# A change to a kernel

A Trainium2 kernel in Tile for eight cores. Each change is traced through the code before it is run; then its result is given, and at the end why.

## The inputs

From the reference program:

~~~python
kernel_name = 'mk_adaln_d1_jaxref_r8_a552fe'
~~~

The reference program's inputs, by name, type and shape, before any split over the cores:

~~~text
L0_attn_x: bfloat16 [2, 1024, 128]
L0_attn_w_dw: bfloat16 [128, 3]
L0_attn_w_pw: bfloat16 [128, 128]
L0_attn_w_qkv: bfloat16 [384, 128]
L0_attn_w_o: bfloat16 [128, 128]
L0_attn_w_gate: bfloat16 [128, 128]
L0_attn_b_gate: bfloat16 [128]
L0_attn_ln_g: bfloat16 [128]
L0_attn_ln_b: bfloat16 [128]
L0_attn_w_moe_gate: bfloat16 [4, 128]
L0_attn_w1: bfloat16 [4, 512, 128]
L0_attn_b1: bfloat16 [4, 512]
L0_attn_w2: bfloat16 [4, 128, 512]
L0_attn_b2: bfloat16 [4, 128]
L0_ffn_wg: bfloat16 [128, 8]
L0_ffn_w_gate: bfloat16 [8, 128, 512]
L0_ffn_w_down: bfloat16 [8, 512, 128]
L0_c: bfloat16 [2, 128]
L0_wmod: bfloat16 [128, 768]
~~~

## The kernel

This version passes the check below.

~~~python
import numpy as np
import concourse.bass as bass
from concourse import mybir
ACT = mybir.ActivationFunctionType
ALU = mybir.AluOpType
AX = mybir.AxisListType
BF = mybir.dt.bfloat16
F32 = mybir.dt.float32
def input_shard_spec():
    return {
        "L0_attn_x": ("core_a", None, None),
        "L0_c": ("core_a", None),
    }
def bc(ap, axis, n):
    shape = list(ap.shape)
    assert shape[axis] == 1
    shape[axis] = n
    return ap.broadcast_to(shape)
def _const_tables():
    import ml_dtypes
    ident = np.eye(128, dtype=np.float32)
    p = np.arange(128)
    s = p % 64
    cmask = (s[:, None] <= np.arange(64)[None, :]).astype(np.float32)
    ltri = (p[:, None] < p[None, :]).astype(np.float32)
    bd = (p[:, None] // 8 == np.arange(16)[None, :]).astype(np.float32)
    m4 = (((p % 32) // 8)[:, None] == np.arange(4)[None, :]).astype(np.float32)
    ca = np.concatenate([ident, cmask, bd, m4], axis=1).astype(ml_dtypes.bfloat16)
    ind = np.zeros((4, 2, 2, 128), np.float32)
    for e in range(4):
        ind[e, e // 2, e % 2, :] = 1.0
    ind = ind.reshape(4, 512).astype(ml_dtypes.bfloat16)
    inv = 1.0 / 10000.0 ** (np.arange(0, 8, 2, dtype=np.float32) / 8)
    th = np.arange(1024, dtype=np.float32)[:, None] * inv[None, :]
    cos = np.cos(th).astype(np.float32)
    sin = np.sin(th).astype(np.float32)
    fi = (p % 8) // 2
    rope = np.zeros((4, 128, 2, 256), np.float32)
    for q in range(4):
        rope[q, :, 0, :] = cos[q * 256:(q + 1) * 256].T[fi]
        rope[q, :, 1, :] = sin[q * 256:(q + 1) * 256].T[fi]
    pc = np.zeros((8, 128, 52), np.float32)
    for c in range(8):
        for r in range(8):
            pc[c, :, r] = float(r // 4 == c // 4 and r < c)
            pc[c, :, 8 + r] = float(r < c)
        pc[c, :, 16] = float(c % 4 != 0)
        pc[c, :, 17] = float(c % 4 == 0)
        tab = np.zeros((128, 2, 2, 4, 2), np.float32)
        for n in range(2):
            t = (c % 4) * 256 + n * 128 + p
            tab[:, n, 0] = cos[t][:, :, None]
            tab[:, n, 1] = sin[t][:, :, None]
        pc[c, :, 20:52] = tab.reshape(128, 32)
    return ca, ltri.astype(ml_dtypes.bfloat16), ind, rope, pc
def kernel(tc, ins, outs):
    nc = tc.nc
    V, S, G, PE, SP = nc.vector, nc.scalar, nc.gpsimd, nc.tensor, nc.sync
    out = outs[0]
    RG = [list(range(8))]
    ca_np, lt_np, ind_np, rope_np, pc_np = _const_tables()
    ca_d = nc.inline_tensor(ca_np, name="ca_tab")
    lt_d = nc.inline_tensor(lt_np, name="lt_tab")
    ind_d = nc.inline_tensor(ind_np, name="ind_tab")
    rope_d = nc.inline_tensor(rope_np, name="rope_tab")
    pc_d = nc.inline_tensor(pc_np, name="pc_tab")
    x_d = ins["L0_attn_x"]
    pid = SP.partition_id()
    q = pid % 4
    with tc.sbuf_pool(name="sb", bufs=1) as sb, tc.psum_pool(name="ps", bufs=1) as ps, tc.manual_schedule():
        cnt = [0]
        def T(shape, dt=BF, name=None, bufs=1, tag=None):
            cnt[0] += 1
            return sb.tile(shape, dt, name=name or f"t{cnt[0]}", tag=tag or name or f"t{cnt[0]}", bufs=bufs)
        def SM(name, dt=F32):
            return ps.tile([128, 512 if dt == F32 else 1024], dt, name=name, tag="sm", bufs=4)
        def BIG(name, n=1024, dt=F32):
            return ps.tile([128, n], dt, name=name, tag="big", bufs=2)
        epst = T([128, 1], F32, "epst")
        V.memset(epst[:], 1e-5)
        xt = T([128, 2, 128], BF, "xt")
        SP.dma_start(out=xt[:], in_=x_d[0, bass.ds(q * 256, 256), :].rearrange("(n p) d -> p n d", p=128))
        xh = T([3, 128], BF, "xh")
        SP.dma_start(out=xh[:], in_=x_d[0, bass.ds((q * 256 + 1021) % 1024, 3), :])
        pc = T([128, 52], F32, "pct")
        SP.dma_start(out=pc[:], in_=pc_d[bass.ds(pid, 1), :, :].rearrange("o p f -> (o p) f"))
        ropek = pc[:, 20:52].rearrange("p (n c f) -> p n c f", n=2, c=2)
        rope = T([128, 2, 256], F32, "rope")
        SP.dma_start(out=rope[:], in_=rope_d[bass.ds(q, 1), :, :, :].rearrange("o p a t -> (o p) a t"))
        ccol = T([128, 1], BF, "ccol")
        S.dma_start(out=ccol[:], in_=ins["L0_c"][:, :].rearrange("o d -> d o"))
        wmod = T([128, 768], BF, "wmod")
        S.dma_start(out=wmod[:, 0:256], in_=ins["L0_wmod"][:, 0:256])
        cb = T([128, 212], BF, "cb")
        S.dma_start(out=cb[:], in_=ca_d[:, :])
        ident = cb[:, 0:128]
        cmask = cb[:, 128:192]
        bdm = cb[:, 192:208]
        wdw = T([128, 3], BF, "wdw")
        S.dma_start(out=wdw[:], in_=ins["L0_attn_w_dw"][:, :])
        wpw = T([128, 128], BF, "wpw")
        G.dma_start(out=wpw[:], in_=ins["L0_attn_w_pw"][:, :])
        wqkv = T([128, 3, 128], BF, "wqkv")
        G.dma_start(out=wqkv[:], in_=ins["L0_attn_w_qkv"][:, :].rearrange("(j p) d -> p j d", p=128))
        wog = T([128, 2, 128], BF, "wog")
        G.dma_start(out=wog[:, 1, :], in_=ins["L0_attn_w_gate"][:, :])
        G.dma_start(out=wog[:, 0, :], in_=ins["L0_attn_w_o"][:, :])
        G.dma_start(out=wmod[:, 256:768], in_=ins["L0_wmod"][:, 256:768])
        bz = T([128, 640], BF, "bz")
        V.memset(bz[:], 0.0)
        b1s = T([128, 512], BF, "b1s")
        V.memset(b1s[:], 0.0)
        ind = T([128, 512], BF, "ind")
        V.memset(ind[:], 0.0)
        nhalf = T([128, 2], F32, "nhalf")
        V.memset(nhalf[:], -0.5)
        ones = T([128, 128], BF, "ones")
        V.memset(ones[:], 1.0)
        vaug = T([128, 2, 16, 9], BF, "vaug")
        V.memset(vaug[:], 1.0)
        dmy = T([128, 1], F32, "dmy")
        S.activation(dmy[:], epst[:], ACT.Exp)
        SP.dma_start(out=bz[0:1, 0:128], in_=ins["L0_attn_b_gate"][:].unsqueeze(0))
        SP.dma_start(out=bz[0:1, 128:640], in_=ins["L0_attn_b2"][:, :].rearrange("e d -> (e d)").unsqueeze(0))
        SP.dma_start(out=b1s[0:4, :], in_=ins["L0_attn_b1"][:, :])
        SP.dma_start(out=ind[0:4, :], in_=ind_d[:, :])
        gbc = T([128, 2], BF, "gbc")
        SP.dma_start(out=gbc[:, 0:1], in_=ins["L0_attn_ln_g"][:].unsqueeze(1))
        SP.dma_start(out=gbc[:, 1:2], in_=ins["L0_attn_ln_b"][:].unsqueeze(1))
        wmg = T([128, 4], BF, "wmg")
        SP.dma_start(out=wmg[:], in_=ins["L0_attn_w_moe_gate"][:, :].rearrange("e d -> d e"), allow_slow_non_contiguous=True)
        wgr = T([128, 8], BF, "wgr")
        SP.dma_start(out=wgr[:], in_=ins["L0_ffn_wg"][:, :])
        ltri = T([128, 128], BF, "ltri")
        SP.dma_start(out=ltri[:], in_=lt_d[:, :])
        def fill(t_, k, n=212):
            for _ in range(k):
                PE.matmul(t_[:, 0:n], ident, cb[:, 0:n], start=True, stop=True)
        st1 = T([128, 3, 6], F32, "st1")
        mv1 = T([128, 3, 2], F32, "mv1")
        ve1 = T([128, 3], F32, "ve1")
        rs1 = T([128, 3], F32, "rs1")
        for n in range(2):
            V.bn_stats(st1[:, n, :], xt[:, n, :])
        for n in range(2):
            V.bn_aggr(mv1[:, n, :], st1[:, n, :])
        V.tensor_scalar(ve1[:, 0:2], mv1[:, 0:2, 1], 1e-5, None, ALU.add)
        G.tensor_tensor(rs1[:, 0:2], ve1[:, 0:2], nhalf[:], ALU.pow)
        V.bn_stats(st1[0:3, 2, :], xh[:])
        V.bn_aggr(mv1[0:3, 2, :], st1[0:3, 2, :])
        V.tensor_scalar(ve1[0:3, 2:3], mv1[0:3, 2, 1:2], 1e-5, None, ALU.add)
        G.tensor_tensor(rs1[0:3, 2:3], ve1[0:3, 2:3], nhalf[0:3, 0:1], ALU.pow)
        w1 = T([128, 4, 4, 128], BF, "w1")
        G.dma_start(out=w1[:], in_=ins["L0_attn_w1"][:, :, :].rearrange("e (p j) d -> p e j d", j=4))
        w2 = T([128, 4, 512], BF, "w2")
        G.dma_start(out=w2[:], in_=ins["L0_attn_w2"][:, :, :].rearrange("e d f -> d e f"))
        wdwf = T([128, 3], F32, "wdwf")
        V.tensor_copy(wdwf[:], wdw[:])
        cex = T([128, 1], F32, "cex")
        S.activation(cex[:], ccol[:], ACT.Tanh, scale=0.5)
        tp0 = SM("tp0", BF)
        tp = SM("tpw", BF)
        wsrc = [wpw[:], wqkv[:, 0, :], wqkv[:, 1, :], wqkv[:, 2, :], wog[:, 1, :], wog[:, 0, :]]
        def wtp(i):
            PE.transpose((tp if i else tp0)[:, i * 128:(i + 1) * 128], wsrc[i], ident)
        wtp(0)
        V.tensor_scalar(cex[:], cex[:], 0.5, 0.5, ALU.mult, ALU.add)
        sc = T([128, 1], BF, "sc")
        V.tensor_tensor(sc[:], cex[:], ccol[:], ALU.mult)
        scb = T([128, 128], BF, "scb")
        V.tensor_copy(scb[:], bc(sc[:], 1, 128))
        mcp = SM("mcp")
        fill(mcp, 10)
        for j in (0, 1):
            PE.matmul(mcp[:, j:j + 1], wmod[:, j * 128:(j + 1) * 128], sc[:], start=True, stop=True)
        for i in range(1, 6):
            wtp(i)
        mrow = SM("mrow")
        PE.matmul(mrow[:, 0:256], scb[:], wmod[:, 0:256], start=True, stop=True)
        for i, j in enumerate((3, 4, 2, 5)):
            PE.matmul(mrow[:, 256 + i:257 + i], wmod[:, j * 128:(j + 1) * 128], sc[:], start=True, stop=True)
        xn = T([128, 2, 128], BF, "xn")
        for n in range(2):
            V.tensor_scalar(xn[:, n, :], xt[:, n, :], mv1[:, n, 0:1], rs1[:, n:n + 1], ALU.subtract, ALU.mult)
        modc = T([128, 4], F32, "modc")
        V.tensor_copy(modc[:, 0:1], mcp[:, 0:1])
        V.tensor_scalar(modc[:, 1:2], mcp[:, 1:2], 1.0, None, ALU.add)
        xnh = T([3, 128], BF, "xnh")
        V.tensor_scalar(xnh[:], xh[:], mv1[0:3, 2, 0:1], rs1[0:3, 2:3], ALU.subtract, ALU.mult)
        modh = T([128, 2], F32, "modh")
        V.tensor_scalar(modh[:], modc[:, 0:2], pc[:, 16:17], None, ALU.mult)
        pwk = T([128, 3, 128], BF, "pwk")
        for k in range(3):
            S.activation(pwk[:, k, :], tp0[:, 0:128], ACT.Copy, scale=wdwf[:, k:k + 1])
        WR = T([128, 6, 128], BF, "WR")
        qk = tp[:, 128:384].rearrange("p (a e) -> p a e", a=2)
        rotv = WR[:, 0:4, :].rearrange("p (a b) (e two) -> p a b e two", b=2, two=2)
        S.copy(WR[:, 0:4, :].rearrange("p (a b) e -> p a b e", b=2)[:, :, 0, :], qk)
        qk2 = qk.rearrange("p a (e two) -> p a e two", two=2)
        S.activation(rotv[:, :, 1, :, 0], qk2[:, :, :, 1], ACT.Copy, scale=-1.0)
        S.copy(rotv[:, :, 1, :, 1], qk2[:, :, :, 0])
        S.copy(WR[:, 4:6, :], tp[:, 384:640].rearrange("p (a e) -> p a e", a=2))
        rows = T([128, 2, 128], F32, "rows")
        S.copy(rows[:], mrow[:, 0:256].rearrange("p (a x) -> p a x", a=2))
        id32 = T([128, 128], F32, "id32")
        G.tensor_copy(id32[:], ident)
        ones32 = T([128, 128], F32, "ones32")
        G.memset(ones32[:], 1.0)
        tx = SM("tx", BF)
        for n in range(2):
            PE.transpose(tx[:, 128 * n:128 * n + 128], xn[:, n, :], ident)
        txh = SM("txh", BF)
        PE.transpose(txh[:, 0:3], xnh[:], ident[0:3, 0:3])
        hT = T([128, 260], BF, "hT")
        h32 = T([128, 260], F32, "h32")
        V.tensor_scalar(hT[:, 3:259], tx[:, 0:256], modc[:, 1:2], modc[:, 0:1], ALU.mult, ALU.add)
        V.tensor_scalar(hT[:, 0:3], txh[:, 0:3], modh[:, 1:2], modh[:, 0:1], ALU.mult, ALU.add)
        S.activation(h32[:, 3:259], tx[:, 0:256], ACT.Identity, scale=modc[:, 1:2], bias=modc[:, 0:1])
        V.tensor_scalar(h32[:, 0:3], txh[:, 0:3], modh[:, 1:2], modh[:, 0:1], ALU.mult, ALU.add)
        wgn = T([128, 128], BF, "wgn")
        S.activation(wgn[:], tp[:, 512:640], ACT.Copy, scale=-1.0)
        wo = T([128, 128], BF, "wo")
        S.activation(wo[:], tp[:, 640:768], ACT.Copy, scale=0.5)
        x1p = SM("x1p")
        for k in range(3):
            PE.matmul(x1p[:, 0:257], pwk[:, k, :], hT[:, k:k + 257], start=(k == 0), stop=(k == 2))
        V.tensor_copy(modc[:, 2:3], mrow[:, 256:257])
        V.tensor_scalar(modc[:, 3:4], mrow[:, 257:258], 1.0, None, ALU.add)
        gcs = T([128, 2], F32, "gcs")
        V.tensor_copy(gcs[:], mrow[:, 258:260])
        gca = T([128, 2], F32, "gca")
        V.scalar_tensor_tensor(gca[:], gcs[:], -1.0, gcs[:], ALU.mult, ALU.max)
        V.tensor_scalar(gcs[:], gcs[:], 0.0, 2.0, ALU.is_ge, ALU.mult)
        V.tensor_scalar(gca[:], gca[:], 0.25, None, ALU.max)
        V.scalar_tensor_tensor(gcs[:], gcs[:], -1.0, gca[:], ALU.add, ALU.mult)
        m4 = T([128, 4], F32, "m4")
        V.tensor_copy(m4[:], cb[:, 208:212])
        x1T = T([128, 258], BF, "x1T")
        V.tensor_tensor(x1T[:, 0:257], x1p[:, 0:257], h32[:, 2:259], ALU.add)
        V.scalar_tensor_tensor(x1T[:, 0:1], x1T[:, 1:2], pc[:, 17:18], x1T[:, 0:1], ALU.mult, ALU.add)
        kp = BIG("kp", 512)
        qp = BIG("qp", 512)
        vp = SM("vp")
        fill(kp, 3)
        xs = [x1T[:, 1 + 128 * n:129 + 128 * n] for n in range(2)]
        for n in range(2):
            PE.matmul(kp[:, n * 256:n * 256 + 256], xs[n], WR[:, 2:4, :].rearrange("p a e -> p (a e)"), start=True, stop=True)
        for n in range(2):
            PE.matmul(vp[:, n * 128:n * 128 + 128], xs[n], WR[:, 4, :], start=True, stop=True)
        for a in range(2):
            PE.matmul(qp[:, a * 256:256 + a * 256], WR[:, a, :], x1T[:, 1:257], start=True, stop=True)
        nmr = T([128, 2], F32, "nmr")
        G.tensor_tensor(nmr[:], mv1[:, 0:2, 0], rs1[:, 0:2], ALU.mult)
        G.tensor_scalar(nmr[:], nmr[:], -1.0, None, ALU.mult)
        htok = T([128, 2, 128], F32, "htok")
        for n in range(2):
            G.tensor_scalar(htok[:, n, :], xt[:, n, :], rs1[:, n:n + 1], nmr[:, n:n + 1], ALU.mult, ALU.add)
        G.tensor_scalar(rows[:, 1, :], rows[:, 1, :], 1.0, None, ALU.add)
        G.tensor_tensor(htok[:], htok[:], bc(rows[:, 1:2, :], 1, 2), ALU.mult)
        G.tensor_tensor(htok[:], htok[:], bc(rows[:, 0:1, :], 1, 2), ALU.add)
        xp = SM("xp")
        for n in range(2):
            for k in range(3):
                PE.matmul(xp[:, n * 128:128 + n * 128], hT[:, 128 * n + 1 + k:128 * n + 129 + k], pwk[:, k, :],
                          start=(n == 0 and k == 0), stop=False, skip_group_check=True)
        dg = T([128, 2, 128], F32, "dg")
        for i in range(2):
            S.activation(dg[:, i, :], ident, ACT.Copy, scale=gcs[:, i:i + 1])
        grp = SM("grp")
        PE.matmul(grp[:, 0:256], ones32[:], dg[:].rearrange("p a e -> p (a e)"), start=True, stop=True)
        x1t = T([128, 2, 128], F32, "x1t")
        kv_ = kp[:, 0:512].rearrange("p (n x) -> p n x", n=2)
        rab = T([128, 2, 2, 128], BF, "rab")
        for c in range(2):
            V.tensor_tensor(rab[:, c].rearrange("p n (h f) -> p n h f", f=8), kv_[:, :, c * 128:(c + 1) * 128].rearrange("p n (h f) -> p n h f", f=8),
                            bc(ropek[:, :, c, :].unsqueeze(2), 2, 16), ALU.mult)
        kr = T([128, 2, 128], BF, "kr")
        V.tensor_tensor(kr[:], rab[:, 0], rab[:, 1], ALU.add)
        ke = T([128, 2, 128], BF, "ke")
        S.copy(vaug[:, :, :, 0:8], vp[:, 0:256].rearrange("p (n h m) -> p n h m", n=2, m=8))
        S.activation(ke[:], kr[:], ACT.Exp)
        kl = T([128, 2, 128], BF, "kl")
        V.tensor_scalar(kl[:], kr[:], 0.0, None, ALU.max)
        ktok = T([128, 2, 128], BF, "ktok")
        V.scalar_tensor_tensor(ktok[:], ke[:], 1.0, kl[:], ALU.min, ALU.add)
        va = [vaug[:, n, :, :].rearrange("p h m -> p (h m)") for n in range(2)]
        stp = SM("stp")
        for n in range(2):
            PE.matmul(stp[:, 0:144], ktok[:, n, :], va[n], start=(n == 0), stop=(n == 1))
        tk = SM("tk", BF)
        for n in range(2):
            PE.transpose(tk[:, n * 128:(n + 1) * 128], ktok[:, n, :], ident)
        s3p = BIG("s3p", 512)
        PE.matmul(s3p[:, 0:144], ktok[:, 0, :], va[0], start=True, stop=True)
        for n in range(2):
            PE.matmul(s3p[:, 144 + n * 144:288 + n * 144], ktok[0:64, n, :], vaug[0:64, n, :, :].rearrange("p h m -> p (h m)"), start=True, stop=True)
        for n in range(2):
            PE.matmul(xp[:, n * 128:128 + n * 128], id32[:], htok[:, n, :], start=False, stop=True, skip_group_check=True)
        gab = T([128, 2, 128], F32, "gab")
        S.copy(gab[:], grp[:, 0:256].rearrange("p (a e) -> p a e", a=2))
        kT = T([128, 256], BF, "kT")
        S.copy(kT[:], tk[:, 0:256])
        gp = BIG("gp", 512)
        for n in range(2):
            o = gp[:, n * 128:128 + n * 128]
            PE.matmul(o, xs[n], WR[:, 5, :], start=True, stop=False)
            PE.matmul(o, x1T[:, 128 * n:128 + 128 * n], wgn[:], start=False, stop=False)
            PE.matmul(o, ones[:], bz[:, 0:128], start=False, stop=True)
        w1T = T([128, 16, 128], BF, "w1T")
        w2T = T([128, 16, 128], BF, "w2T")
        w2v = w2[:].rearrange("d e (p j) -> d e j p", j=4)
        def wtr(get, hh, t_):
            for i in range(8):
                PE.transpose(t_[:, i * 128:(i + 1) * 128], get(2 * hh + i // 4, i % 4), ident)
        def wev(dst, hh, t_):
            S.copy(dst[:, 8 * hh:8 * hh + 8, :], t_[:].rearrange("p (a e) -> p a e", a=8))
        qab = T([128, 2, 256], BF, "qab")
        V.tensor_tensor(qab[:], qp[:, 0:512].rearrange("p (a t) -> p a t", a=2), rope[:], ALU.mult)
        stm = T([128, 16, 9], F32, "stm")
        V.tensor_tensor(stm[:], stp[:, 0:144].rearrange("p (h m) -> p h m", h=16), bc(bdm.unsqueeze(2), 2, 9), ALU.mult)
        qr = T([128, 256], BF, "qr")
        V.tensor_tensor(qr[:], qab[:, 0], qab[:, 1], ALU.add)
        loc = T([128, 9], F32, "loc")
        V.tensor_reduce(loc[:], stm[:].rearrange("p h m -> p m h"), AX.X, ALU.add)
        ev = T([128, 8, 9], F32, "ev")
        with tc.collective(replica_groups=RG, shared_outs=[ev[:]], sems=1) as cc:
            (r,) = cc.sems
            inc = cc.remote_dma_broadcast_einops(ev[:], loc[:], remote_sem=r, repeat="R p f -> S p R f")
            cc.wait_inc(r, inc, acquire=[ev[:]])
        fup = T([128, 8, 512], BF, "fup")
        fdn = T([128, 8, 4, 128], BF, "fdn")
        V.memset(fdn[0:1, 0, 0, 0:1], 0.0)
        V.memset(fdn[0:1, 4, 0, 0:1], 0.0)
        V.memset(fup[0:1, 0, 0:1], 0.0)
        V.memset(fup[0:1, 4, 0:1], 0.0)
        for hh in range(2):
            SP.dma_start(out=fdn[:, 4 * hh:4 * hh + 4], in_=ins["L0_ffn_w_down"][4 * hh:4 * hh + 4, :, :].rearrange("e (p j) d -> p e j d", j=4))
        for hh in range(2):
            SP.dma_start(out=fup[:, 4 * hh:4 * hh + 4], in_=ins["L0_ffn_w_gate"][4 * hh:4 * hh + 4, :, :].rearrange("e d f -> d e f"))
        gbf = T([128, 2], F32, "gbf")
        G.tensor_copy(gbf[:], gbc[:])
        pmk = T([128, 8, 128], BF, "pmk")
        qx = T([128, 256], BF, "qx")
        S.activation(qx[:], qr[:], ACT.Exp)
        s3c = T([128, 432], BF, "s3c")
        S.copy(s3c[:], s3p[:, 0:432])
        s3 = T([128, 3, 144], BF, "pst")
        G.tensor_tensor(s3[:].rearrange("p a (h m) -> p a h m", m=9), s3c[:].rearrange("p (a h m) -> p a h m", a=3, m=9),
                        bc(bc(bdm.unsqueeze(1).unsqueeze(3), 1, 3), 3, 9), ALU.mult)
        S.copy(x1t[:], xp[:, 0:256].rearrange("p (n d) -> p n d", n=2))
        G.tensor_tensor(bz[0:1, 128:640].rearrange("p (e d) -> p e d", e=4), bz[0:1, 128:640].rearrange("p (e d) -> p e d", e=4), bc(gab[0:1, 0:1, :], 1, 4), ALU.mult)
        ql = T([128, 256], BF, "ql")
        V.tensor_scalar(ql[:], qr[:], 0.0, None, ALU.max)
        V.tensor_scalar(w2[:], w2[:], gcs[:, 0:1], None, ALU.mult)
        qT = T([128, 256], BF, "qT")
        V.scalar_tensor_tensor(qT[:], qx[:], 1.0, ql[:], ALU.min, ALU.add)
        qe = T([128, 4, 256], BF, "qe")
        for j in range(4):
            if j < 3:
                V.tensor_scalar(qe[:, j, :], qT[:], m4[:, j:j + 1], None, ALU.mult)
            else:
                S.activation(qe[:, j, :], qT[:], ACT.Copy, scale=m4[:, j:j + 1])
        gt = T([128, 2, 128], F32, "gt")
        S.activation(gt[:], gp[:, 0:256].rearrange("p (n d) -> p n d", n=2), ACT.Tanh, scale=0.5)
        scp = []
        for g in range(4):
            sp_ = SM(f"sc{g}")
            scp.append(sp_)
            if g == 0:
                fill(sp_, 3)
            for n in range(2):
                for hf in range(2):
                    c0 = n * 128 + hf * 64
                    PE.matmul(sp_[64 * hf:64 * hf + 64, n * 256:(n + 1) * 256],
                              kT[32 * g:32 * g + 32, c0:c0 + 64], qe[32 * g:32 * g + 32, :, c0:c0 + 64],
                              start=True, stop=True)
        pm = T([128, 8, 9], F32, "pm")
        V.tensor_tensor(pm[:], ev[:], bc(pc[:, 0:8].unsqueeze(2), 2, 9), ALU.mult)
        pr = T([128, 9], F32, "pr")
        V.tensor_reduce(pr[:], pm[:].rearrange("p r m -> p m r"), AX.X, ALU.add)
        pbd = T([128, 16, 9], BF, "pbd")
        V.tensor_tensor(pbd[:], bc(bdm.unsqueeze(2), 2, 9), bc(pr[:].unsqueeze(1), 1, 16), ALU.mult)
        sco = []
        for g in range(4):
            s_ = T([128, 2, 4, 64], BF, f"s{g}")
            sv = s_[:].rearrange("p n h t -> p (n h) t")
            if g < 1:
                V.tensor_tensor(sv, scp[g][:].rearrange("p (a t) -> p a t", t=64), bc(cmask.unsqueeze(1), 1, 8), ALU.mult)
            else:
                su = T([128, 8, 64], BF, f"su{g}")
                S.copy(su[:], scp[g][:].rearrange("p (a t) -> p a t", t=64))
                V.tensor_tensor(sv, su[:], bc(cmask.unsqueeze(1), 1, 8), ALU.mult)
            sco.append(s_)
        R2 = range(2)
        ups, hids, dns = {}, {}, {}
        def bias(u):
            L, n, pr_ = u
            if u == F10:
                ups[u] = [SM(f"up010{i}") for i in R2]
                for i in R2:
                    for j in range(4):
                        PE.matmul(ups[u][i][:, j * 128:(j + 1) * 128], b1s[:].rearrange("e (p j) -> e j p", j=4)[:, j, :],
                                  ind[:, i * 128:(i + 1) * 128], start=(j == 0), stop=False, skip_group_check=True)
                return
            if u not in ups:
                ups[u] = BIG(f"up{L}{n}{pr_}")
            if L == 0:
                for j in range(4):
                    PE.matmul(ups[u][:, j * 256:(j + 1) * 256], b1s[:].rearrange("e (p j) -> e j p", j=4)[:, j, :],
                              ind[:, pr_ * 256:(pr_ + 1) * 256], start=(j % 2 == 0), stop=False, skip_group_check=True)
        F00, F01, F10, F11 = [(0, n, p_) for n in R2 for p_ in R2]
        M = {(n, p_): (1, n, p_) for n in R2 for p_ in range(4)}
        nump = BIG("nump")
        for n in range(2):
            PE.matmul(nump[:, n * 512:n * 512 + 144], qT[:, n * 128:(n + 1) * 128], pbd[:].rearrange("p h m -> p (h m)"), start=True, stop=False, skip_group_check=True)
        PE.matmul(nump[:, 512:656], qT[:, 128:256], s3[:, 0, :], start=False, stop=False, skip_group_check=True)
        for n in range(2):
            PE.matmul(nump[64:128, n * 512:n * 512 + 144], qT[:, n * 128 + 64:n * 128 + 128], s3[:, 1 + n, :], start=False, stop=False, skip_group_check=True)
        def intra(g):
            for pair in (((0, 0), (1, 1)), ((1, 0), (0, 1))):
                for h in range(4 * g, 4 * g + 4):
                    for n, hf in pair:
                        PE.matmul(nump[64 * hf:64 * hf + 64, n * 512 + h * 9:n * 512 + h * 9 + 9],
                                  sco[g][64 * hf:64 * hf + 64, n, h % 4, :],
                                  vaug[64 * hf:64 * hf + 64, n, h, :], start=False, stop=(g == 3), skip_group_check=True)
        ups[F00] = BIG("up000")
        tw = []
        fill(ups[F00], 1)
        intra(0)
        tw.append(SM("tw10", BF))
        wtr(lambda e, j: w1[:, e, j, :], 0, tw[0])
        wev(w1T, 0, tw[0])
        intra(1)
        intra(2)
        intra(3)
        tw.append(SM("tw11", BF))
        wtr(lambda e, j: w1[:, e, j, :], 1, tw[1])
        wev(w1T, 1, tw[1])
        nv = nump[:].rearrange("p (n x) -> p n x", n=2)[:, :, 0:144].rearrange("p n (h m) -> p n h m", m=9)
        den = T([128, 2, 16], F32, "den")
        at = T([128, 2, 128], BF, "at")
        atT = T([128, 2, 128], BF, "atT")
        x2 = T([128, 2, 128], F32, "x2")
        st2 = T([128, 2, 6], F32, "st2")
        mv2 = T([128, 2, 2], F32, "mv2")
        rs2 = T([128, 2], F32, "rs2")
        xn2 = T([128, 2, 128], F32, "xn2")
        h1T = T([128, 2, 128], BF, "h1T")
        for n in R2:
            V.tensor_scalar(den[:, n, :], nv[:, n, :, 8], 1e-6, None, ALU.add)
        for n in R2:
            V.reciprocal(den[:, n, :], den[:, n, :])
        for n in R2:
            V.tensor_tensor(at[:, n, :].rearrange("p (h m) -> p h m", m=8), nv[:, n, :, 0:8], bc(den[:, n, :].unsqueeze(2), 2, 8), ALU.mult)
        def gfold(e):
            G.tensor_tensor(fdn[:, e], fdn[:, e], bc(gab[:, 1:2, :], 1, 4), ALU.mult)
        for e in (0, 1, 2, 3, 4):
            gfold(e)
        ta = [SM(f"ta{n}", BF) for n in R2]
        ao = []
        for n in R2:
            PE.transpose(ta[n][:, 0:128], at[:, n, :], ident)
        tw.append(SM("tw20", BF))
        for i in range(4):
            PE.transpose(tw[2][:, i * 128:(i + 1) * 128], w2v[:, i // 4, i % 4, :], ident)
        for n in R2:
            V.tensor_copy(atT[:, n, :], ta[n][:, 0:128])
        for n in R2:
            ao.append(SM(f"ao{n}"))
            PE.matmul(ao[n][:, 0:128], atT[:, n, :], wo[:], start=True, stop=True)
        for i in range(4, 8):
            PE.transpose(tw[2][:, i * 128:(i + 1) * 128], w2v[:, i // 4, i % 4, :], ident)
        wev(w2T, 0, tw[2])
        tw.append(SM("tw21", BF))
        wtr(lambda e, j: w2v[:, e, j, :], 1, tw[3])
        wev(w2T, 1, tw[3])
        S.activation(dmy[:], epst[:], ACT.Silu)
        for n in R2:
            V.scalar_tensor_tensor(x2[:, n, :], gt[:, n, :], 1.0, ao[n][:, 0:128], ALU.add, ALU.mult)
        for n in R2:
            V.tensor_tensor(x2[:, n, :], x2[:, n, :], x1t[:, n, :], ALU.add)
        for n in R2:
            V.bn_stats(st2[:, n, :], x2[:, n, :])
        ve2 = T([128, 2], F32, "ve2")
        for n in R2:
            V.bn_aggr(mv2[:, n, :], st2[:, n, :])
            V.tensor_scalar(ve2[:, n:n + 1], mv2[:, n, 1:2], 1e-5, None, ALU.add)
            G.tensor_tensor(rs2[:, n:n + 1], ve2[:, n:n + 1], nhalf[:, 0:1], ALU.pow)
        xb = T([128, 2, 128], F32, "xb")
        G.tensor_tensor(xb[:], x2[:], bc(gab[:, 0:1, :], 1, 2), ALU.mult)
        G.tensor_tensor(xb[:], xb[:], xt[:], ALU.add)
        for e in (5, 6, 7):
            gfold(e)
        io = T([128, 8], F32, "io")
        G.iota(io[:], [[1, 8]], base=0, channel_multiplier=0, allow_small_or_imprecise_dtypes=True)
        wgf = T([128, 8], F32, "wgf")
        G.tensor_copy(wgf[:], wgr[:])
        G.tensor_copy(pmk[:], bc(pc[:, 8:16].unsqueeze(2), 2, 128))
        def up(u):
            L, n, pr_ = u
            for j in range(4):
                for i in R2:
                    e = pr_ * 2 + i
                    o = ups[u][i][:, j * 128:j * 128 + 128] if u == F10 else ups[u][:, j * 256 + i * 128:j * 256 + i * 128 + 128]
                    if L == 0:
                        PE.matmul(o, w1T[:, e * 4 + j, :], h1T[:, n, :], start=False, stop=True, skip_group_check=True)
                    else:
                        PE.matmul(o, fup[:, e, :].rearrange("d (p j) -> d j p", j=4)[:, j, :], h2T[:, n, :], start=True, stop=True)
        def act(u):
            L, n, pr_ = u
            hids[u] = T([128, 4, 2, 128], BF, f"hid{L}{n}{pr_}", bufs=5, tag="hid")
            if u == F10:
                for i in R2:
                    S.activation(hids[u][:, :, i, :], ups[u][i][:].rearrange("p (j t) -> p j t", j=4), ACT.Silu)
                return
            S.activation(hids[u][:].rearrange("p j i t -> p (j i t)"), ups[u][:], ACT.Gelu if L else ACT.Silu)
        def down(u):
            L, n, pr_ = u
            if L == 1 and n == 0 and pr_ % 2 == 1:
                t_, off = dns[(L, n, pr_ - 1)][0], 256
            else:
                t_, off = SM(f"dn{L}{n}{pr_}"), 0
            dns[u] = (t_, off)
            if L == 0:
                PE.matmul(t_[:, off:off + 256], ones[:], bz[:, 128 + pr_ * 256:384 + pr_ * 256], start=True, stop=False, skip_group_check=True)
            for i in R2:
                e = pr_ * 2 + i
                for j in range(4):
                    PE.matmul(t_[:, off + i * 128:off + i * 128 + 128], hids[u][:, j, i, :], w2T[:, e * 4 + j, :] if L == 0 else fdn[:, e, j, :],
                              start=(L == 1 and j == 0), stop=(j == 3), skip_group_check=(L == 0))
        def dn(L, n, e):
            t_, off = dns[(L, n, e // 2)]
            return t_[:, off + (e % 2) * 128:off + (e % 2) * 128 + 128]
        mx = T([128, 2], F32, "mx")
        lg = T([128, 2, 4], F32, "lg")
        tg = T([128, 2, 4], F32, "tg")
        gw = T([128, 2, 4], F32, "gw")
        bias(F00)
        bias(F01)
        lgt = SM("lgt")
        def warm(t_, k):
            for _ in range(k):
                PE.matmul(t_[:, 0:512], ident, w1T[:, 0:4, :].rearrange("p a e -> p (a e)"), start=True, stop=True)
        warm(lgt, 3)
        t2 = [lgt[:, 128 * n:128 * n + 128] for n in R2]
        for n in R2:
            V.tensor_scalar(xn2[:, n, :], x2[:, n, :], mv2[:, n, 0:1], rs2[:, n:n + 1], ALU.subtract, ALU.mult)
        for n in R2:
            PE.transpose(t2[n], xn2[:, n, :], id32[:])
        for n in R2:
            V.tensor_scalar(h1T[:, n, :], t2[n], gbf[:, 0:1], gbf[:, 1:2], ALU.mult, ALU.add)
        lgq = SM("lgq")
        lgp = [lgq[:, 4 * n:4 + 4 * n] for n in R2]
        def weave(*lists):
            lists = [list(l) for l in lists]
            while any(lists):
                for l in lists:
                    if l:
                        l.pop(0)()
        def gate_in(n):
            return [lambda: V.tensor_reduce(mx[:, n:n + 1], lgp[n], AX.X, ALU.max),
                    lambda: V.tensor_scalar(lg[:, n, :], lgp[n], mx[:, n:n + 1], None, ALU.subtract)]
        def gate_tanh(n):
            S.activation(tg[:, n, :], lg[:, n, :], ACT.Tanh, scale=0.5)
        def gate_out(n):
            return [lambda: V.tensor_scalar(lg[:, n, :], tg[:, n, :], -1.0, 1.0, ALU.mult, ALU.add),
                    lambda: V.reciprocal(lg[:, n, :], lg[:, n, :]),
                    lambda: V.scalar_tensor_tensor(lg[:, n, :], tg[:, n, :], 1.0, lg[:, n, :], ALU.add, ALU.mult),
                    lambda: V.tensor_reduce(mx[:, n:n + 1], lg[:, n, :], AX.X, ALU.add),
                    lambda: V.reciprocal(mx[:, n:n + 1], mx[:, n:n + 1]),
                    lambda: V.tensor_scalar(gw[:, n, :], lg[:, n, :], mx[:, n:n + 1], None, ALU.mult)]
        up(F00)
        act(F00)
        for n in R2:
            PE.matmul(lgp[n], h1T[:, n, :], wmg[:], start=True, stop=True)
        weave(gate_in(0), gate_in(1))
        gate_tanh(0)
        gate_tanh(1)
        up(F01)
        act(F01)
        weave(gate_out(0), gate_out(1))
        bias(F10)
        up(F10)
        act(F10)
        down(F00)
        down(F01)
        bias(F11)
        up(F11)
        act(F11)
        dmy2 = T([128, 1], F32, "dmy2")
        S.activation(dmy2[:], epst[:], ACT.Gelu)
        down(F10)
        down(F11)
        acc1 = [xb[:, n, :] for n in R2]
        xr = T([128, 2, 128], F32, "xr")
        st3 = T([128, 2, 6], F32, "st3")
        mv3 = T([128, 2, 2], F32, "mv3")
        rs3 = T([128, 2], F32, "rs3")
        xn3 = T([128, 2, 128], F32, "xn3")
        h2T = T([128, 2, 128], BF, "h2T")
        h2f = T([128, 2, 128], F32, "h2f")
        m8 = T([128, 2, 8], F32, "m8")
        i8 = T([128, 2, 8], mybir.dt.uint32, "i8")
        i8f = T([128, 2, 2], F32, "i8f")
        mk = T([128, 2, 2, 8], BF, "mk")
        def ffn1_acc(n, pr_):
            for e in (2 * pr_, 2 * pr_ + 1):
                if e == 3:
                    na = xr[:, n, :]
                else:
                    na = T([128, 128], F32, f"a{n}{e}", bufs=4, tag="acc")[:]
                V.scalar_tensor_tensor(na, dn(0, n, e), gw[:, n, e:e + 1], acc1[n], ALU.mult, ALU.add)
                acc1[n] = na
        ve3 = T([128, 2], F32, "ve3")
        def ln3a(n):
            V.bn_stats(st3[:, n, :], xr[:, n, :])
            V.bn_aggr(mv3[:, n, :], st3[:, n, :])
            V.tensor_scalar(ve3[:, n:n + 1], mv3[:, n, 1:2], 1e-5, None, ALU.add)
            G.tensor_tensor(rs3[:, n:n + 1], ve3[:, n:n + 1], nhalf[:, 0:1], ALU.pow)
        def ln3b(n):
            V.tensor_scalar(xn3[:, n, :], xr[:, n, :], mv3[:, n, 0:1], rs3[:, n:n + 1], ALU.subtract, ALU.mult)
        t3 = {}
        def h2(n):
            t3[n] = SM(f"t3{n}")
            PE.transpose(t3[n][:, 0:128], xn3[:, n, :], id32[:])
            if n == 0:
                S.activation(h2T[:, n, :], t3[n][:, 0:128], ACT.Identity, scale=modc[:, 3:4], bias=modc[:, 2:3])
                S.activation(h2f[:, n, :], t3[n][:, 0:128], ACT.Identity, scale=modc[:, 3:4], bias=modc[:, 2:3])
            else:
                V.tensor_scalar(h2f[:, n, :], t3[n][:, 0:128], modc[:, 3:4], modc[:, 2:3], ALU.mult, ALU.add)
                V.tensor_copy(h2T[:, n, :], h2f[:, n, :])
        def logits(n):
            PE.matmul(t3[n][:, 128:136], h2f[:, n, :], wgf[:], start=True, stop=True)
        def route(n):
            return [lambda: V.max(m8[:, n, :], t3[n][:, 128:136]),
                    lambda: V.max_index(i8[:, n, :], m8[:, n, :], t3[n][:, 128:136]),
                    lambda: V.tensor_copy(i8f[:, n, :], i8[:, n, 0:2]),
                    lambda: V.tensor_tensor(mk[:, n], bc(io[:].unsqueeze(1), 1, 2), bc(i8f[:, n, :].unsqueeze(2), 2, 8), ALU.is_equal)]
        mkv = mk[:].rearrange("p n c e -> p n (c e)")
        ld = T([128, 2, 8], F32, "ld")
        tt = T([128, 2, 8], F32, "tt")
        ta1 = T([128, 2, 8], F32, "ta1")
        pe_ = T([128, 2, 8], F32, "pe_")
        ssum = T([128, 2], F32, "ssum")
        p12 = T([128, 2], F32, "p12")
        g12 = T([128, 2, 2], F32, "g12")
        wm = T([128, 2, 2, 8], F32, "wm")
        def gates_ld(n):
            return [lambda: V.tensor_tensor(ld[:, n, :], m8[:, n, :], bc(m8[:, n, 0:1], 1, 8), ALU.subtract)]
        def gates_tanh(n):
            S.activation(tt[:, n, :], ld[:, n, :], ACT.Tanh, scale=0.5)
        def gates(n):
            return [lambda: V.tensor_scalar(ta1[:, n, :], tt[:, n, :], -1.0, 1.0, ALU.mult, ALU.add),
                    lambda: V.reciprocal(ta1[:, n, :], ta1[:, n, :]),
                    lambda: V.scalar_tensor_tensor(pe_[:, n, :], tt[:, n, :], 1.0, ta1[:, n, :], ALU.add, ALU.mult),
                    lambda: V.tensor_reduce(ssum[:, n:n + 1], pe_[:, n, :], AX.X, ALU.add),
                    lambda: V.tensor_scalar(p12[:, n:n + 1], pe_[:, n, 1:2], 1.0, None, ALU.add),
                    lambda: V.scalar_tensor_tensor(p12[:, n:n + 1], ssum[:, n:n + 1], 1e-9, p12[:, n:n + 1], ALU.mult, ALU.max),
                    lambda: V.reciprocal(g12[:, n, 0:1], p12[:, n:n + 1]),
                    lambda: V.tensor_tensor(g12[:, n, 1:2], g12[:, n, 0:1], pe_[:, n, 1:2], ALU.mult),
                    lambda: V.tensor_tensor(wm[:, n], mk[:, n], bc(g12[:, n, :].unsqueeze(2), 2, 8), ALU.mult)]
        bias(M[0, 0])
        warm(ups[M[0, 0]], 2)
        ffn1_acc(0, 0)
        ffn1_acc(0, 1)
        ln3a(0)
        ffn1_acc(1, 0)
        ln3b(0)
        ffn1_acc(1, 1)
        h2(0)
        ln3a(1)
        up(M[0, 0])
        act(M[0, 0])
        logits(0)
        bias(M[0, 1])
        up(M[0, 1])
        act(M[0, 1])
        ln3b(1)
        r0 = route(0)
        weave(r0[:2], gates_ld(0))
        h2(1)
        weave(r0[2:])
        bias(M[0, 2])
        up(M[0, 2])
        gates_tanh(0)
        act(M[0, 2])
        logits(1)
        r1, ga0, ga1 = route(1), gates(0), gates(1)
        cs = T([128, 16], BF, "cs")
        cs_op = [lambda: V.tensor_tensor(cs[:], mkv[:, 0, :], mkv[:, 1, :], ALU.add)]
        weave(r1[:1] + gates_ld(1) + r1[1:] + cs_op, ga0[:5])
        gates_tanh(1)
        down(M[0, 0])
        ec = T([128, 8, 16], BF, "ec")
        with tc.collective(replica_groups=RG, shared_outs=[ec[:]], sems=1) as cc:
            (r,) = cc.sems
            inc = cc.remote_dma_broadcast_einops(ec[:], cs[:], remote_sem=r, repeat="R p f -> S p R f")
            cc.wait_inc(r, inc, acquire=[ec[:]])
        weave(ga0[5:], ga1)
        bias(M[0, 3])
        up(M[0, 3])
        act(M[0, 3])
        down(M[0, 1])
        bias(M[1, 0])
        up(M[1, 0])
        act(M[1, 0])
        cp = SM("cp")
        PE.matmul(cp[:, 0:32], ltri[:], mk[:].rearrange("p n c e -> p (n c e)"), start=True, stop=False, skip_group_check=True)
        PE.matmul(cp[:, 16:32], ones[:], mkv[:, 0, :], start=False, stop=False, skip_group_check=True)
        cpv = cp[:, 0:32].rearrange("p (n f) -> p n f", n=2)
        for r_ in range(8):
            PE.matmul(cpv, pmk[:, r_, :], bc(ec[:, r_:r_ + 1, :], 1, 2), start=False, stop=False, skip_group_check=True)
        for r_ in range(8):
            PE.matmul(cpv[:, :, 8:16], ones[:], bc(ec[:, r_:r_ + 1, 0:8], 1, 2), start=False, stop=(r_ == 7), skip_group_check=True)
        wk_ = T([128, 2, 2, 8], F32, "wk_")
        V.scalar_tensor_tensor(wk_[:].rearrange("p n c e -> p (n c e)"), cp[:, 0:32], 512.0, wm[:].rearrange("p n c e -> p (n c e)"), ALU.is_lt, ALU.mult)
        we = T([128, 2, 8], F32, "we")
        V.tensor_tensor(we[:], wk_[:, :, 0, :], wk_[:, :, 1, :], ALU.add)
        fin = T([128, 2, 128], BF, "fin")
        every = [T([32, 8, 512], BF, f"every{n}") for n in R2]
        orow = out[:, :, :].flatten().rearrange("(r n p f) -> n p r f", r=8, n=2, p=32)
        def send(n):
            with tc.collective(replica_groups=RG, shared_outs=[every[n][:]], sems=1) as cc:
                (r,) = cc.sems
                inc = cc.remote_dma_broadcast_einops(every[n][:], fin[:, n, :], remote_sem=r, repeat="R (p k) d -> S p R (k d)", sizes={"k": 4})
                cc.wait_inc(r, inc, acquire=[every[n][:]])
            SP.dma_start(out=orow[n], in_=every[n][:])
        def macc(n, e, src, dst=None):
            if dst is None:
                dst = T([128, 128], F32, f"m{n}{e}", bufs=6, tag="macc")[:]
            if src is None:
                V.tensor_scalar(dst, dn(1, n, e), we[:, n, e:e + 1], None, ALU.mult)
            else:
                V.scalar_tensor_tensor(dst, dn(1, n, e), we[:, n, e:e + 1], src, ALU.mult, ALU.add)
            return dst
        hl = []
        def last_up(e):
            ul = BIG(f"ul{e}", 512)
            for j in range(4):
                PE.matmul(ul[:, j * 128:j * 128 + 128], fup[:, e, :].rearrange("d (p j) -> d j p", j=4)[:, j, :], h2T[:, 1, :], start=True, stop=True)
            hl.append(T([128, 4, 128], BF, f"hl{e}"))
            S.activation(hl[-1][:].rearrange("p j t -> p (j t)"), ul[:], ACT.Gelu)
        down(M[0, 2])
        bias(M[1, 1])
        up(M[1, 1])
        act(M[1, 1])
        down(M[0, 3])
        bias(M[1, 2])
        up(M[1, 2])
        act(M[1, 2])
        down(M[1, 0])
        a, b = xr[:, 0, :], None
        for e in range(0, 8, 2):
            a = macc(0, e, a)
            b = macc(0, e + 1, b)
        V.tensor_tensor(fin[:, 0, :], a, b, ALU.add)
        send(0)
        last_up(6)
        down(M[1, 1])
        last_up(7)
        down(M[1, 2])
        lasts = []
        c, d = xr[:, 1, :], None
        for e in (0, 2, 4):
            c = macc(1, e, c)
            d = macc(1, e + 1, d)
        for i in R2:
            dl = SM(f"dl{i}")
            for j in range(4):
                PE.matmul(dl[:, 0:128], hl[i][:, j, :], fdn[:, 6 + i, j, :], start=(j == 0), stop=(j == 3))
            lasts.append(dl)
        dns[(1, 1, 3)] = (lasts[0], 0)
        c = macc(1, 6, c)
        dns[(1, 1, 3)] = (lasts[1], -128)
        d = macc(1, 7, d)
        V.tensor_tensor(fin[:, 1, :], c, d, ALU.add)
        send(1)
~~~

## The check

Each version is built for the chip and then run in the instruction-level simulator with its race detector on. The run must end, and the outputs must be finite and agree with the reference within bounds. A version can fail by a data race, a semaphore race, a deadlock, NaN or inf, wrong values, a read of memory that it has not written, or a refusal by the build. The simulator fills memory that was never written with NaN and refuses most reads of bytes that still belong to an earlier tile. Tile gives a tile its slot at its first write; tiles of one tag take their slots in the order in which the code first writes them, while other ready work may be reordered; a deadlock over slots is found when the kernel is built. The race detector takes semaphore waits and drains, with what follows from them, as order. Queue order serves between TensorE's matmuls and transposes, except in the row-tile case below; on another engine it does not order a compute instruction's write after an earlier compute instruction's read, whatever the distance. It also counts as data races, when nothing orders them, two engines on one PSUM bank and 32-partition quadrant, reads included; two matmuls from different row tiles of one tiling mode into one bank and quadrant; and two Pool instructions in which different Q7 cores both read or both write the same 16 partitions, the cores being counted from each operand's start partition. A wait on an engine's compute instruction covers its earlier compute instructions. Most reads of SBUF or PSUM bytes last written under another tensor's name are refused, padding included.

## Change 1, to the kernel above

~~~diff
--- before.py
+++ after.py
@@ -402,6 +402,9 @@
                         PE.matmul(ups[u][i][:, j * 128:(j + 1) * 128], b1s[:].rearrange("e (p j) -> e j p", j=4)[:, j, :],
                                   ind[:, i * 128:(i + 1) * 128], start=(j == 0), stop=False, skip_group_check=True)
                 return
+            if u in SPLIT:
+                ups[u] = [SM(f"up{L}{n}{pr_}{i}") for i in R2]
+                return
             if u not in ups:
                 ups[u] = BIG(f"up{L}{n}{pr_}")
             if L == 0:
@@ -410,6 +413,7 @@
                               ind[:, pr_ * 256:(pr_ + 1) * 256], start=(j % 2 == 0), stop=False, skip_group_check=True)
         F00, F01, F10, F11 = [(0, n, p_) for n in R2 for p_ in R2]
         M = {(n, p_): (1, n, p_) for n in R2 for p_ in range(4)}
+        SPLIT = (F10, M[0, 2])
         nump = BIG("nump")
         for n in range(2):
             PE.matmul(nump[:, n * 512:n * 512 + 144], qT[:, n * 128:(n + 1) * 128], pbd[:].rearrange("p h m -> p (h m)"), start=True, stop=False, skip_group_check=True)
@@ -501,17 +505,19 @@
             for j in range(4):
                 for i in R2:
                     e = pr_ * 2 + i
-                    o = ups[u][i][:, j * 128:j * 128 + 128] if u == F10 else ups[u][:, j * 256 + i * 128:j * 256 + i * 128 + 128]
+                    o = ups[u][i][:, j * 128:j * 128 + 128] if u in SPLIT else ups[u][:, j * 256 + i * 128:j * 256 + i * 128 + 128]
                     if L == 0:
                         PE.matmul(o, w1T[:, e * 4 + j, :], h1T[:, n, :], start=False, stop=True, skip_group_check=True)
                     else:
                         PE.matmul(o, fup[:, e, :].rearrange("d (p j) -> d j p", j=4)[:, j, :], h2T[:, n, :], start=True, stop=True)
-        def act(u):
+        def act(u, mid=lambda: None):
             L, n, pr_ = u
             hids[u] = T([128, 4, 2, 128], BF, f"hid{L}{n}{pr_}", bufs=5, tag="hid")
-            if u == F10:
+            if u in SPLIT:
                 for i in R2:
-                    S.activation(hids[u][:, :, i, :], ups[u][i][:].rearrange("p (j t) -> p j t", j=4), ACT.Silu)
+                    S.activation(hids[u][:, :, i, :], ups[u][i][:].rearrange("p (j t) -> p j t", j=4), ACT.Gelu if L else ACT.Silu)
+                    if i == 0:
+                        mid()
                 return
             S.activation(hids[u][:].rearrange("p j i t -> p (j i t)"), ups[u][:], ACT.Gelu if L else ACT.Silu)
         def down(u):
@@ -683,14 +689,15 @@
         bias(M[0, 2])
         up(M[0, 2])
         gates_tanh(0)
-        act(M[0, 2])
+        down(M[0, 0])
         logits(1)
         r1, ga0, ga1 = route(1), gates(0), gates(1)
         cs = T([128, 16], BF, "cs")
         cs_op = [lambda: V.tensor_tensor(cs[:], mkv[:, 0, :], mkv[:, 1, :], ALU.add)]
-        weave(r1[:1] + gates_ld(1) + r1[1:] + cs_op, ga0[:5])
-        gates_tanh(1)
-        down(M[0, 0])
+        def routing():
+            weave(r1[:1] + gates_ld(1) + r1[1:] + cs_op, ga0[:5])
+            gates_tanh(1)
+        act(M[0, 2], routing)
         ec = T([128, 8, 16], BF, "ec")
         with tc.collective(replica_groups=RG, shared_outs=[ec[:]], sems=1) as cc:
             (r,) = cc.sems
@@ -704,6 +711,7 @@
         bias(M[1, 0])
         up(M[1, 0])
         act(M[1, 0])
+        down(M[0, 2])
         cp = SM("cp")
         PE.matmul(cp[:, 0:32], ltri[:], mk[:].rearrange("p n c e -> p (n c e)"), start=True, stop=False, skip_group_check=True)
         PE.matmul(cp[:, 16:32], ones[:], mkv[:, 0, :], start=False, stop=False, skip_group_check=True)
@@ -740,7 +748,6 @@
                 PE.matmul(ul[:, j * 128:j * 128 + 128], fup[:, e, :].rearrange("d (p j) -> d j p", j=4)[:, j, :], h2T[:, 1, :], start=True, stop=True)
             hl.append(T([128, 4, 128], BF, f"hl{e}"))
             S.activation(hl[-1][:].rearrange("p j t -> p (j t)"), ul[:], ACT.Gelu)
-        down(M[0, 2])
         bias(M[1, 1])
         up(M[1, 1])
         act(M[1, 1])
@@ -748,11 +755,19 @@
         bias(M[1, 2])
         up(M[1, 2])
         act(M[1, 2])
+        t_ = dns[M[0, 0]][0]
+        y = T([128, 4, 128], BF, "y")
+        V.tensor_tensor(y[:], t_[:, 0:512].rearrange("p (e d) -> p e d", e=4), bc(we[:, 0, 0:4].unsqueeze(2), 2, 128), ALU.mult)
+        fac = SM("fac")
+        for i in range(4):
+            PE.matmul(fac[:, 0:128], ident, y[:, i, :], start=(i == 0), stop=(i == 3))
         down(M[1, 0])
-        a, b = xr[:, 0, :], None
-        for e in range(0, 8, 2):
-            a = macc(0, e, a)
-            b = macc(0, e + 1, b)
+        b = macc(0, 5, None)
+        xf = T([128, 128], F32, "xf")
+        V.tensor_tensor(xf[:], fac[:, 0:128], xr[:, 0, :], ALU.add)
+        a = macc(0, 4, xf[:])
+        b = macc(0, 7, b)
+        a = macc(0, 6, a)
         V.tensor_tensor(fin[:, 0, :], a, b, ALU.add)
         send(0)
         last_up(6)
~~~

### Trace

1. Hunks in order.
 (a) `bias`: a unit in `SPLIT` other than F10 gets two one-bank "sm" tiles and no bias matmul.
 (b) `SPLIT = (F10, M[0, 2])`.
 (c) `up` and `act` use `u in SPLIT`; `act` gains `mid`, called after the i=0 activation, and picks Gelu or Silu by L.
 (d) `down(M[0, 0])` moves before `logits(1)`; routing and `gates_tanh(1)` run inside `act(M[0, 2], routing)`.
 (e) `down(M[0, 2])` moves before `cp`, and its old call goes.
 (f) New `y` (SBUF BF), `fac` ("sm"), `xf`; the macc chain for n=0 covers only experts 4 to 7.

2. Names. Is `SPLIT` bound before use? `bias`, `up` and `act` read it only when called, and the first call, `bias(F00)`, follows the `SPLIT` line. F10 still returns in its own earlier branch with its b1 matmuls, so its `start=False` in `up` still adds onto them. M[0,2] has L=1, so `up` uses `start=True, stop=True` per block and needs no bias. The new tile names up1020, up1021, y, fac and xf clash with nothing; the old "up102" is gone.

3. Shapes in the split `act`. `up` writes `ups[u][i][:, j*128:j*128+128]` for j 0..3, which fills 512 fp32, one bank. The activation reads it as "p (j t)" into `hids[u][:, :, i, :]`, a [128,4,128] view. `down` reads `hids[u][:, j, i, :]`, the same indexing. For j=0, j=2 and j=3 the `start=True` clears bits of the bank but not data, and each earlier block was a complete group, so nothing is lost. F10 has L=0 and keeps Silu; M[0,2] gets Gelu, as in the unsplit line.

4. Could the "sm" tag, bufs=4, deadlock? First writes in code order from the first layer's down: dn000, dn001, dn010, dn011, t30, t31, up1020, up1021, dn100, dn102, cp, fac, dn110, dn111, dn112, dl0, dl1. It is enough for each that the tile four back is released, and that is what "needs" means below:
 t30 needs dn000 and t31 needs dn001: `ffn1_acc(0, 0)` and `(0, 1)`, both earlier.
 up1020 needs dn010 and up1021 needs dn011: `ffn1_acc(1, 0)` and `(1, 1)`, both before `h2(0)`.
 dn100 needs t30: its last reader is `max_index` in `r0[:2]`, earlier.
 dn102 needs t31: read by `r1`, inside `routing`, earlier.
 cp needs up1020 and fac needs up1021: both activations are earlier.
 For dn110 the tile four back is dn100: is anything after `y` still reading it? `macc(0, 0..3)` no longer occurs, so `y` is the last reader, and it precedes `down(M[1, 0])`.
 For dn111 it is dn102: the four maccs precede `send(0)`, which precedes `down(M[1, 1])`.
 For dn112 it is cp, read by `wk_`. For dl0 it is fac, read by `xf`. For dl1 it is dn110, read by `macc(1, 0)` and `(1, 1)` in the loop before it.
 Every release is by an instruction earlier in the code.

5. "big", bufs=2, from F00 on: F00, F01, F11, M00, M01, M03, M10, M11, M12, ul6, ul7. One tile left the chain. M03 needs M00, read by `act(M[0, 0])`; M10 needs M01, read likewise. Each reader precedes the new first write.

6. "hid", bufs=5: F00, F01, F10, F11, M00, M01, M02, M03, M10, M11, M12. M02 needs F01 (`down(F01)`, early). M03 needs F10 and M10 needs F11, both freed before. M11 needs M00: `down(M[0, 0])` is now even earlier. M12 needs M01: `down(M[0, 1])` comes before `bias(M[1, 0])`. No tile waits on a later reader.

7. Do the in-order engine queues form a cycle around `routing`? TensorE: up(M02), down(M00), logits(1). ScalarE: act(M00), act(M01), tanh(0), Gelu i=0, tanh(1), Gelu i=1. VectorE: r0, then r1 woven with `ga0[:5]`. down(M00) waits for act(M00). logits(1) waits for `h2f[:, 1]`, written by VectorE in `h2(1)`. tanh(1) waits for `gates_ld(1)`, which needs logits(1), which needs nothing from Gelu i=1. `ga0[0]` needs tanh(0), which precedes Gelu i=0. Every edge goes back in code order. `cs` is produced inside `act`, before the collective that sends it; the five remaining `ga0` steps still run after it.

8. `dns` ordering. `down(M[0, 1])` takes `dns[(1, 0, 0)][0]`, offset 256, and `down(M[0, 3])` takes `dns[(1, 0, 2)][0]`; both even units were called earlier. down(M02) follows both activations that write its hid. The `start` of the second half clears bits of groups already finished and leaves their data.

9. Is `y` legal and fully written underneath? `t_[:, 0:512]` is dn100: columns 0..255 from down(M00), 256..511 from down(M01), all before. As "p (e d)" it is [128,4,128], and `we[:, 0, 0:4].unsqueeze(2)` broadcasts to the same shape. The Trainium skill's PSUM page allows VectorE one tensor input from PSUM; here the other is `we` in SBUF, written just after `cp`. The output is SBUF bf16. An elementwise multiply is not an accumulation.

10. `fac`: lhsT `ident` is bf16 128x128, rhs `y[:, i, :]` bf16, `start` only at i=0, 128 columns in its own bank. By the Trainium skill's TensorE page the product is `lhsT.T @ rhs`, so this is the fp32 sum of y_0 to y_3. TensorE waits on VectorE's `y`, which waits on `we`, thence `cp` earlier on TensorE: no cycle. `xf` reads one PSUM input and `xr`.

11. The sum: xr + experts 0..3 through `xf`, 4 and 6 in `a`, 5 and 7 in `b`. `dn(1, 0, 5)` is dn102 columns 128..255 and `dn(1, 0, 7)` columns 384..511. Eight experts, each once. The extra rounding is bf16 on four products, the precision `fin` already has, so a bound on values is the one thing not proved by the print.

12. "macc", bufs=6: m05, m04, m07, m06, m10, m11, then m12 needs m05, read by m07. Closed. SBUF grows by 1 KiB + 512 B, small.

13. PSUM conflicts: VectorE reading dn100 for `y` follows TensorE's down(M01) by data dependence; up1020, up1021 and dn100 hold separate banks while live. Tile's tracking orders the reuses in step 4.

14. Weighing: no fault was met. The riskiest new access is the full-bank read of dn100 by `y` before dn110 may take that slot; `down(M[1, 0])`, written after `y`, with no later `macc(0, 0..3)`, closes it. The remaining doubt is the bf16 rounding. The forecast is a pass.

Verdict before the run: it passes the check (chance of passing: 88 in 100).

### Result

The version passed the check.

## Why change 1 passed

A near version read memory that it had not written, or went out of bounds:

~~~text
concourse.bass_interp.WorkerFailure: Worker process crashed during simulation: 1 (exit code 1), 2 (exit code 1), 3 (exit code 1), 4 (exit code 1), 5 (exit code 1), 6 (exit code 1), 7 (exit code 1), 8 (exit code 1)
Worker 1 raised RuntimeError: Attempt to read data for sbuf tensor ld_751 (id: 129) accessed memory that's uninitialized
(The other workers' errors are in this exception's `raised`, and on stderr.)
~~~

From that version to this one:

~~~diff
--- before.py
+++ after.py
@@ -690,5 +690,4 @@
         up(M[0, 2])
         gates_tanh(0)
-        act(M[0, 2], lambda: gates_tanh(1))
         down(M[0, 0])
         logits(1)
@@ -696,5 +695,8 @@
         cs = T([128, 16], BF, "cs")
         cs_op = [lambda: V.tensor_tensor(cs[:], mkv[:, 0, :], mkv[:, 1, :], ALU.add)]
-        weave(r1[:1] + gates_ld(1) + r1[1:] + cs_op, ga0[:5])
+        def routing():
+            weave(r1[:1] + gates_ld(1) + r1[1:] + cs_op, ga0[:5])
+            gates_tanh(1)
+        act(M[0, 2], routing)
         ec = T([128, 8, 16], BF, "ec")
         with tc.collective(replica_groups=RG, shared_outs=[ec[:]], sems=1) as cc:
~~~

The easiest place to break is the moved `gates_tanh(1)`. It reads `ld[:, 1, :]`, whose only writer is the operation in `gates_ld(1)`. That writer runs inside `weave(r1[:1] + gates_ld(1) + r1[1:] + cs_op, ga0[:5])`. Here `routing()` calls that weave and then `gates_tanh(1)`, and `act(M[0, 2], routing)` runs it after the i=0 Gelu, so the write comes before the read in code order and the dependency can be tracked.

The near version called `act(M[0, 2], lambda: gates_tanh(1))` before `logits(1)` and before the weave. There the Tanh was recorded with no earlier writer of `ld[:, 1, :]`. The message names `ld_751` as uninitialized; the reader is that Tanh, since only `gates_tanh` reads `ld`, and `gates_tanh(0)` follows the write of `ld[:, 0, :]` by `gates_ld(0)`. The deciding rule, from the message and the stated check, is that most reads of bytes not yet written are refused, this Tanh's among them. In the starting kernel, `gates_tanh(1)` after the weave protected it.

The other new read, `y` over dn100, is sound: `down(M[0, 0])` and `down(M[0, 1])` fill columns 0..511 first. `y` is also its last reader, before `down(M[1, 0])`.

On a chip. No chip run of this version is shown, and a pass in the simulator leaves that open.

The trace in hindsight. Step 7 decided it: it says tanh(1) "waits for `gates_ld(1)`". It argued this against a cycle, not against an unwritten `ld`, but the order is the one that matters. Step 3 is incomplete where it says "For j=0, j=2 and j=3 the `start=True` clears bits": all four trips, j=1 included, pass `start=True`; the conclusion stands. Step 7 is false where it speaks of "the five remaining `ga0` steps": `gates` returns nine operations, so four remain after `ga0[:5]`; its order is unaffected. The slot chains of steps 4, 5, 6 and 12 recount correctly. The result settles the bf16 rounding doubt of steps 11 and 14 for this check's inputs. No step rested on a left-out line.

To carry over. When operations are moved into a callback run in the middle of another function, check for each read in the callback that its writer has already been issued, before the call point or earlier in the callback, not only later in the code.
